# A change to a kernel

A Trainium2 kernel in raw Bass for eight cores. Each change is traced through the code before it is run; then its result is given, and at the end why.

## The inputs

From the reference program:

~~~python
kernel_name = 'mk_sandwich_d1_jaxref_1024_4cd6b0'
def setup_inputs(seed: int = 0):
    np.random.seed(seed)
    _w = jnp.asarray
    def _L0_attn_setup():
        import jax, jax.numpy as jnp
        import numpy as np
        B, N, QD = (4, 4096, 1024)
        HEADS, DIM_HEAD = (8, 64)
        HID = HEADS * DIM_HEAD
        SCALE = DIM_HEAD ** (-0.5)
        key = jax.random.key(seed)
        ks = jax.random.split(key, 6)
        s_in = 1.0 / np.sqrt(QD)
        s_h = 1.0 / np.sqrt(HID)
        return {'x': jax.random.normal(ks[0], (B, N, QD), dtype=jnp.float32), 'Wq': jax.random.uniform(ks[1], (QD, HID), jnp.float32, -s_in, s_in), 'Wk': jax.random.uniform(ks[2], (QD, HID), jnp.float32, -s_in, s_in), 'Wv': jax.random.uniform(ks[3], (QD, HID), jnp.float32, -s_in, s_in), 'Wo': jax.random.uniform(ks[4], (HID, QD), jnp.float32, -s_h, s_h), 'bo': jax.random.uniform(ks[5], (QD,), jnp.float32, -s_h, s_h)}
    _L0_attn_in = _L0_attn_setup()
    def _L0_ffn_setup():
        import jax, jax.numpy as jnp
        import numpy as np
        TOP_K = 2
        key = jax.random.key(seed)
        ks = jax.random.split(key, 8)
        B, S, D = (2, 2048, 1024)
        N_r, N_s = (16, 2)
        u = jax.random.normal(ks[0], (B, S, D), dtype=jnp.float32)
        centroids = jax.random.normal(ks[1], (N_r, D), dtype=jnp.float32)
        expert_biases = jnp.zeros((N_r,), dtype=jnp.float32)
        Wr = jax.random.normal(ks[2], (N_r, D, D), dtype=jnp.float32) * (1.0 / np.sqrt(D))
        br = jax.random.normal(ks[3], (N_r, D), dtype=jnp.float32) * 0.01
        Ws = jax.random.normal(ks[4], (N_s, D, D), dtype=jnp.float32) * (1.0 / np.sqrt(D))
        bs = jax.random.normal(ks[5], (N_s, D), dtype=jnp.float32) * 0.01
        return {'u': u, 'centroids': centroids, 'expert_biases': expert_biases, 'Wr': Wr, 'br': br, 'Ws': Ws, 'bs': bs}
    _L0_ffn_in = _L0_ffn_setup()
    _d = {
        "L0_attn_x": _L0_attn_in["x"],
        "L0_attn_Wq": _L0_attn_in["Wq"],
        "L0_attn_Wk": _L0_attn_in["Wk"],
        "L0_attn_Wv": _L0_attn_in["Wv"],
        "L0_attn_Wo": _L0_attn_in["Wo"],
        "L0_attn_bo": _L0_attn_in["bo"],
        "L0_ffn_centroids": _L0_ffn_in["centroids"],
        "L0_ffn_expert_biases": _L0_ffn_in["expert_biases"],
        "L0_ffn_Wr": _L0_ffn_in["Wr"],
        "L0_ffn_br": _L0_ffn_in["br"],
        "L0_ffn_Ws": _L0_ffn_in["Ws"],
        "L0_ffn_bs": _L0_ffn_in["bs"],
    }
    _x0 = _d["L0_attn_x"]
    _d["L0_attn_x"] = jax.random.normal(jax.random.fold_in(jax.random.key(seed), 1), (8, 4096, 1024), dtype=_x0.dtype)
    del _x0
    return _d
~~~

## The kernel

This version passes the check below. Parts that the changes do not touch are left out, as marked.

~~~python
from contextlib import contextmanager
import numpy as np
import ml_dtypes
import concourse.bass as bass
import concourse.mybir as mybir
from concourse.bass_utils import run_bass_kernel_spmd
F32 = mybir.dt.float32
BF16 = mybir.dt.bfloat16
U32 = mybir.dt.uint32
I32 = mybir.dt.int32
AF = mybir.ActivationFunctionType
ALU = mybir.AluOpType
AX = mybir.AxisListType
N_CORES = 8
NTOK = 4096
D = 1024
P = 128
NT = NTOK // P
NG = NT // 4
# ... lines 20 to 23 left out
NE = 16
NSH = 2
EPS = 1e-5
CAP = NTOK // P
NSLOT = 2 * NTOK // P + NE - 1
# ... lines 29 to 34 stand in the diff
class Queues:
    def __init__(self):
        self.lists = {k: [] for k in "PVAGS"}
        self.count = {}
        self.token = {}
# ... lines 40 to 42 left out
    def own(self, eng, fn):
        self.lists[eng].append((fn, None, 0))
    def put(self, eng, key, fn, chan=None, n=1):
        chan, step = (chan, 16 * n) if chan else (eng, 1)
        self.count[chan] = self.count.get(chan, 0) + step
        assert key not in self.token, key
        self.token[key] = (chan, self.count[chan])
        self.lists[eng].append((fn, chan, step))
    def wait(self, e, *key):
        chan, value = self.token[key]
        mark = (self.now, chan)
        if self.seen.get(mark, 0) < value:
            self.seen[mark] = value
            e.wait_ge(self.sem[chan], value)
    def emit(self, eng, e):
        self.now = eng
        for fn, chan, step in self.lists[eng]:
            done = fn(e)
            if chan is None:
                continue
            if chan != eng:
                for one in done:
                    one.then_inc(self.sem[chan], 16)
            else:
                if done is not None:
                    done.then_inc(self.sem[chan], 1)
@contextmanager
def from_table(nc, e, prefix, tab, row, cols):
    first = nc.next_id()
    regs = [e.alloc_register(f"row{row}_{c}_{first}") for c, _ in cols]
    for reg, (c, _) in zip(regs, cols):
# ... lines 74 to 82 left out
        e.free_register(bass.RegisterHandle(name=tmp.name, engine=tmp.engine))
def build_nc():
# ... lines 85 to 105 left out
    xd = internal("xd", [NE * NTOK, D], BF16)
    yr = internal("yr", [NSLOT * P, D], F32)
    gtd = internal("gtd", [NE + NSH, NTOK], BF16)
    size = 212736
    base, _ = nc.bump_sbuf(size, "left", align_bytes=128)
# ... lines 111 to 114 left out
    WB = 131072
# ... lines 116 to 126 left out
    upper = sq[:, P:2 * P]
    ones = sq[:, 2 * P:3 * P]
    rows3 = sq[:, 3 * P:4 * P]
    ct = const("ct", [P, 8 * NE], BF16)
    ebr = const("ebr", [P, NE], F32)
    cst = const("cst", [P, 80], F32)
    iota16 = cst[:, 0:16]
    ebase = cst[:, 16:32]
# ... lines 135 to 140 left out
    pos = const("pos", [P, 2 * NT], U32)
    gate = const("gate", [P, 2 * NT], F32)
# ... lines 143 to 146 left out
    eall = const("eall", [P, 2 * NT], F32)
# ... lines 148 to 165 left out
    s4 = const("s4", [P, 64], F32)
    mx = const("mx", [P, 32], F32)
    mi = const("mi", [P, 32], U32)
    d4 = const("d4", [P, 68], F32)
    e4 = const("e4", [P, 68], F32)
    mf = const("mf", [P, 8], F32)
    oh = [const(f"oh{i}", [P, 64], F32) for i in range(2)]
    Mc = const("Mc", [P, 80], BF16)
    M4 = const("M4", [P, 64], BF16)
    rt1 = const("rt1", [P, 64], F32)
    rt2 = const("rt2", [P, 64], F32)
    Gb = const("Gb", [P, 64], BF16)
    assert cur[0] - RO >= 2 * D
    sm4 = const("sm4", [P, 4], F32)
    posf = const("posf", [P, 8], F32)
    TM = (cur[0] + 127) // 128 * 128
# ... lines 182 to 208 left out
    ub = [at(f"ub{i}", [P, D], BF16, (WB + 16384 if i < 8 else TM + 4096 - 16384) + i * 2048) for i in range(NU)]
    uT = [at(f"uT{i}", [P, D], BF16, TM + i * 2048) for i in range(2)]
    gts = at("gts", [NE, 512], BF16, TM + 16384)
# ... lines 212 to 218 left out
    rr = [at(f"rr{i}", [P, D], F32, WB + (i * 4096 if i < 4 else 32768)) for i in range(5)]
    zo = [at(f"zo{i}", [P, D], F32, WB + 36864 + i * 4096) for i in range(2)]
    uT2 = [at(f"uT2_{i}", [P, D], BF16, WB + 45056 + i * 2048) for i in range(2)]
    gtx = [at(f"gtx{i}", [NE + NSH, NTOK // 4], BF16, V8 + i * 2048) for i in range(2)]
    acc = [at(f"acc{i}", [P, D], F32, TM + i * 4096) for i in range(3)]
    ub2 = [at(f"ub2_{i}", [P, D], BF16, (TM + 12288 if i < 2 else V8) + i * 2048) for i in range(4)]
    brx = at("brx", [NE + NSH, D], BF16, RO)
    assert TM + 17408 <= size, (TM, size)
    PA = nc.alloc_psum_tensor
    pa = [PA(f"pa{i}", [P, 1024], F32) for i in range(2)]
    pm = [pa[0][:, 0:512], pa[0][:, 512:1024], pa[1][:, 0:512], pa[1][:, 512:1024]]
# ... lines 230 to 237 stand in the diff
    class Ring:
        def __init__(self, n):
            self.n, self.users, self.rel = n, {}, []
        def take(self, key, release):
            k = len(self.rel)
            prev = self.rel[k - self.n] if k >= self.n else None
            self.rel.append(release)
            self.users[key] = (k % self.n, prev)
        def bank(self, key):
            return self.users[key][0]
        def free(self, e, key):
            prev = self.users[key][1]
            if prev is not None:
                wait(e, *prev)
    rT = Ring(2)
    rM = Ring(4)
    def setup():
        put("S", ("sq",), lambda e: [e.dma_start(out=sq[:], in_=sq_in[:])], "d_sq")
        for t in range(8):
            X(t)
        def v0(e):
            e.memset(epsc[:], EPS)
            e.memset(ones16[:], 1.0)
            e.memset(Mc[:], 0.0)
            return e.memset(ctx[:], 0.0)
        put("V", ("set",), v0)
        put("G", ("wk",), lambda e: (wait(e, "X", 0), [e.dma_start(out=wkb[:], in_=wk[:])])[-1], "d_wk")
        put("G", ("wv",), lambda e: (wait(e, "X", 3), [e.dma_start(out=wvb[:], in_=wv[:])])[-1], "d_wv")
        put("G", ("wq",), lambda e: (wait(e, "wk"), [e.dma_start(out=wqb[:], in_=wq[:])])[-1], "d_wq")
    def tables_in(g):
        if g == 1:
            put("S", ("bof",), lambda e: [e.dma_start(out=bof[:], in_=bo[:])], "d_bof")
            put("S", ("cst",), lambda e: [e.dma_start(out=cst[:], in_=cst_in[:])], "d_cst")
            put("S", ("ebr",), lambda e: [e.dma_start(out=ebr[:], in_=ebi[:])], "d_ebr")
            put("G", ("ct",), lambda e: [e.dma_start(out=ct[:], in_=cen[:])], "d_ct")
# ... lines 273 to 277 left out
    def X(t):
        def f(e):
            if t >= RES + 4:
                wait(e, "H", t - 4)
            if t >= 8:
                wait(e, "X", t - 8)
            if t == 4:
                wait(e, "wk")
            return [e.dma_start(out=xt(t)[:], in_=xin[t * P:(t + 1) * P, :])]
        put("S", ("X", t), f, f"d_x{t % 8}")
    def ST(t):
        g, i = divmod(t, 4)
        def f(e):
            wait(e, "X", t)
            if g >= 2:
                wait(e, "RS", g - 2)
            b = bn[t % 2]
            e.bn_stats(b[:, 0:6], xt(t)[:, 0:512])
            e.bn_stats(b[:, 6:12], xt(t)[:, 512:1024])
            e.drain()
            return e.bn_aggr(ag[g % 2][:, 2 * i:2 * i + 2], b[:, 0:12])
# ... lines 299 to 313 left out
        def f(e):
            wait(e, "RS", g)
            if t >= 2:
                wait(e, "TH", t - 2)
            return e.tensor_scalar(hb[t % 2][:], xt(t)[:], ag[g % 2][:, 2 * i:2 * i + 1],
                                   rs[g % 2][:, i:i + 1], ALU.subtract, ALU.mult)
        put("V", ("H", t), f)
    def TH(t):
        key = ("TH", t)
# ... lines 323 to 335 left out
        def f(e):
            wait(e, "TH", t)
            if g >= 2:
                wait(e, "Q", 4 * (g - 2) + 3)
            o = hT[g % 2][:].rearrange("p (k n) -> p k n", k=8)[:, :, i * P:(i + 1) * P]
            return e.copy(o, pT[rT.bank(("TH", t))][:].rearrange("p (k n) -> p k n", k=8))
        put("A", ("EH", t), f)
    def K(g, c):
        key = ("K", g, c)
# ... lines 345 to 369 left out
        def f(e):
            wait(e, "KM", g, c)
            if g >= 1:
                wait(e, "TK", g - 1, c)
            if g >= 2:
                wait(e, "EU", g - 2)
            return e.activation(ekT[c][:], pm[rM.bank(("K", g, c))], AF.Exp, bias=nmk[g % 2][:, c:c + 1],
                                accum_out=sgk[g % 2][:, c:c + 1])
        put("A", ("KE", g, c), f)
    def TK(g, c):
        def f(e):
            wait(e, "KE", g, c)
            if g >= 1:
                wait(e, "EK", g - 1, 1)
            for i in range(4):
                m = e.transpose(pK[i // 2][:, (i % 2) * 512 + c * P:(i % 2) * 512 + (c + 1) * P],
                                ekT[c][:, i * P:(i + 1) * P], eye)
            return m
        put("P", ("TK", g, c), f)
    def EK(g, h):
        def f(e):
            wait(e, "TK", g, 3)
            if g >= 1:
                wait(e, "E", g - 1)
            return e.copy(ek[h][:], pK[h])
# ... lines 395 to 397 left out
        key = ("V", t)
# ... lines 399 to 410 left out
        def f(e):
            wait(e, "V", t)
            if t >= 4:
                wait(e, "E", t // 4 - 1)
            return e.copy(vb[t % 4][:], pm[rM.bank(("V", t))])
        put("A", ("EV", t), f)
    def E(g):
        key = ("E", g)
# ... lines 419 to 433 left out
        def f(e):
            wait(e, "DK", g)
            wait(e, "EU", g - 1)
            return e.activation(alk[:], dmk[:], AF.Exp)
# ... lines 438 to 463 left out
        key = ("Q", t)
        rM.take(key, ("QS", t))
        def f(e):
            if g == 0:
                wait(e, "wq")
            rM.free(e, key)
            for k in range(8):
                m = e.matmul(pm[rM.bank(key)], hT[g % 2][:, k * 512 + i * P:k * 512 + (i + 1) * P],
                             wqb[:, k * HID:(k + 1) * HID], start=(k == 0), stop=(k == 7))
            return m
# ... lines 474 to 479 left out
        def f(e):
            wait(e, "Q", t)
            if t >= 2:
                wait(e, "QE", t - 2)
            b = pm[rM.bank(("Q", t))]
            e.tensor_reduce(nqm[t % 2][:].rearrange("p (h o) -> p h o", o=1), heads(b), AX.X, ALU.max, negate=True)
            e.drain()
            return e.tensor_tensor(heads(qs[t % 2][:]), heads(b), over(nqm[t % 2][:]), ALU.add)
        put("V", ("QS", t), f)
    def QE(t):
        def f(e):
            wait(e, "QS", t)
            if t >= 2:
                wait(e, "QN", t - 2)
            return e.activation(qe[t % 2][:], qs[t % 2][:], AF.Exp)
        put("A", ("QE", t), f)
    def QR(t):
        def f(e):
            wait(e, "QE", t)
            if t >= 2:
                wait(e, "QN", t - 2)
            e.tensor_reduce(qsm[t % 2][:].rearrange("p (h o) -> p h o", o=1), heads(qe[t % 2][:]), AX.X, ALU.add)
            e.drain()
            return e.reciprocal(rq[t % 2][:], qsm[t % 2][:])
        put("V", ("QR", t), f)
    def QN(t):
        def f(e):
            wait(e, "QR", t)
            if t >= 2:
                wait(e, "TQ", t - 2)
            return e.tensor_tensor(heads(qn[t % 2][:]), heads(qe[t % 2][:]), over(rq[t % 2][:]), ALU.mult)
        put("G", ("QN", t), f)
    def TQ(t):
        key = ("TQ", t)
        rT.take(key, ("EQ", t))
        def f(e):
            wait(e, "QN", t)
            rT.free(e, key)
            for c in range(4):
                m = e.transpose(pT[rT.bank(key)][:, c * P:(c + 1) * P], qn[t % 2][:, c * P:(c + 1) * P], eye)
            return m
        put("P", key, f)
    def EQ(t):
        def f(e):
            wait(e, "TQ", t)
            return e.copy(qT[t][:], pT[rT.bank(("TQ", t))][:, 0:512])
# ... lines 526 to 549 left out
        def f(e):
            if q >= 4:
                wait(e, "PS", q - 4)
            return [e.dma_start(out=stg[q % 4][:], in_=wr[n][:, c])]
# ... lines 554 to 556 left out
        def f(e):
            wait(e, "PL", q)
            return [e.dma_start(out=wbf[n][:, c], in_=stg[q % 4][:])]
# ... lines 560 to 707 left out
    def WO():
        def wo_f(e):
            wait(e, "K", NG - 1, 3)
            return [e.dma_start(out=wob[:], in_=wo[:])]
        put("G", ("wo",), wo_f, "d_wo")
    def TC():
        key = ("TC",)
        rT.take(key, ("EC",))
        def tc(e):
            wait(e, "EU", NG - 1)
# ... lines 718 to 722 left out
        put("V", ("EC",), lambda e: (wait(e, "TC"), e.tensor_copy(ctxT[:], pT[rT.bank(key)][:, 0:512]))[-1])
# ... lines 724 to 765 left out
    def X2(t):
        def f(e):
            wait(e, "Q", NT - 1)
            if t >= RES + 12:
                wait(e, "WSO", NG - 1)
            if t >= RES + 14:
                for q in range(4 * len(PRE) - 4, 4 * len(PRE)):
                    wait(e, "PS", q)
            return [e.dma_start(out=xh[t][:], in_=xin[t * P:(t + 1) * P, :])]
# ... lines 775 to 792 left out
    def S1(t):
        def f(e):
# ... lines 795 to 798 left out
            e.bn_stats(b[:, 0:6], pa[t % 2][:, 0:512])
            e.bn_stats(b[:, 6:12], pa[t % 2][:, 512:1024])
            e.drain()
            return e.bn_aggr(ag[t % 2][:, 0:2], b[:, 0:12])
        put("V", ("S1", t), f)
    def R1(t):
        def f(e):
            wait(e, "S1", t)
            if t >= 2:
                wait(e, "Y", t - 2)
            e.activation(lv[t % 2][:, 0:1], ag[t % 2][:, 1:2], AF.Ln, bias=epsc[:])
            e.drain()
            return e.activation(rs[t % 2][:, 0:1], lv[t % 2][:, 0:1], AF.Exp, scale=-0.5)
        put("A", ("R1", t), f)
    def Y(t):
        def f(e):
# ... lines 815 to 817 left out
            e.tensor_tensor(cA[:, t:t + 1], ag[t % 2][:, 0:1], rs[t % 2][:, 0:1], ALU.mult)
            e.scalar_tensor_tensor(xh[t][:], pa[t % 2][:], rs[t % 2][:, 0:1], xh[t][:], ALU.mult, ALU.add,
                                   accum_out=sml[t % 2][:, 0:1])
            e.drain()
            return e.tensor_scalar(nm2[:, t:t + 1], sml[t % 2][:, 0:1], -1.0 / D, None, ALU.mult)
        put("V", ("Y", t), f)
    def un(t):
        return ub[(t - NT + NU) % NU]
    def SQ(t):
# ... lines 827 to 833 stand in the diff
            e.activation(sml[t % 2][:, 2:3], sml[t % 2][:, 1:2], AF.Ln, bias=epsc[:], scale=1.0 / D)
            e.drain()
            m = e.activation(rs2[:, t:t + 1], sml[t % 2][:, 2:3], AF.Exp, scale=-0.5)
            if t % 2:
# ... lines 838 to 841 left out
    def U(t):
        def f(e):
            wait(e, "SQ", t)
            if t % 2:
                return e.tensor_scalar(un(t)[:], xh[t][:], nm2[:, t:t + 1], rs2[:, t:t + 1], ALU.add, ALU.mult)
            e.drain()
            return e.activation(un(t)[:], xh[t][:], AF.Identity, bias=nr2[:, t:t + 1], scale=rs2[:, t:t + 1])
        put("V" if t % 2 else "A", ("U", t), f)
    def TU(t):
        key = ("TU", t)
        rT.take(key, ("EU2", t))
        def f(e):
            wait(e, "U", t)
            rT.free(e, key)
            for k in range(8):
                m = e.transpose(pT[rT.bank(key)][:, k * P:(k + 1) * P], un(t)[:, k * P:(k + 1) * P], eye)
            return m
        put("P", key, f)
    def EU2(t):
        def f(e):
            wait(e, "TU", t)
            if t >= 2:
# ... lines 864 to 906 stand in the diff
        def f(e):
# ... lines 908 to 964 stand in the diff
        rT.take(key, ("EG", b))
# ... lines 966 to 1016 stand in the diff
                W(s + 1)
            if 0 <= s - 3 < NT:
# ... lines 1019 to 1035 stand in the diff
                R1(s)
                Y(s)
            if 0 <= s - 1 < NT:
# ... lines 1039 to 1048 stand in the diff
            if 24 + q < 4 * len(PRE):
                if odd:
                    PS(24 + q)
                else:
                    PL(24 + q)
# ... lines 1054 to 1056 left out
    def ZZ():
        def zz(e):
            wait(e, "W", 17)
            return e.memset(zero[:], 0.0)
# ... lines 1061 to 1068 stand in the diff
        S = s4[:, 32:48]
        A = s4[:, 48:64]
        B = d4[:, 0:16]
        off = d4[:, 16:32]
        tmp = d4[:, 32:48]
        sc = [mx[:, i:i + 1] for i in range(24)]
        big = xsT[0][:].bitcast(F32)
        tf = at("tf", [P, 8], F32, TM + 15488)
# ... lines 1077 to 1085 stand in the diff
                            thr32.rearrange("p (o c) -> p o c", o=1).to_broadcast([P, 16, 32]), ALU.is_gt)
            e.tensor_scalar(A, n16, pcol, None, ALU.add)
            dr()
            e.tensor_reduce(T.rearrange("p (a o) -> p a o", o=1), big.rearrange("p (a c) -> p a c", a=16), AX.X, ALU.add)
            e.tensor_tensor(tmp, A, ebase, ALU.add)
            dr()
            e.scalar_tensor_tensor(B, T, float(P), A, ALU.mult, ALU.is_le)
            dr()
            e.scalar_tensor_tensor(tmp, B, float(2 * NE * NTOK), tmp, ALU.mult, ALU.add)
# ... lines 1095 to 1097 left out
        def tb(e):
            wait(e, "ZX")
            dr = e.drain
            e.tensor_tensor_scan(S, ones16[:], T, 0.0, ALU.mult, ALU.add)
            dr()
            e.tensor_scalar(sc[21], S[:, 15:16], -1.0, pcol, ALU.add, ALU.min)
            e.tensor_scalar(sc[22], S[:, 15:16], -1.0, pcol, ALU.add, ALU.is_ge)
            dr()
            e.tensor_tensor(S, S, T, ALU.subtract)
            e.tensor_scalar(sc[18], sc[22], -3.0, 3.0, ALU.mult, ALU.add)
            e.tensor_scalar(sc[23], sc[21], -1.0, None, ALU.add)
# ... lines 1109 to 1111 left out
            e.tensor_scalar(tmp, iota16, -float(NTOK), None, ALU.mult)
            dr()
            e.reduce_sum(sc[0], A, axis=AX.X)
            e.reduce_sum(sc[1], B, axis=AX.X)
            e.scalar_tensor_tensor(off, S, float(P), tmp, ALU.mult, ALU.add)
            dr()
            e.tensor_tensor(tmp, A, S, ALU.mult)
            dr()
            e.reduce_max(sc[2], tmp, axis=AX.X)
            e.tensor_scalar(sc[3], sc[0], -1.0, None, ALU.add)
            e.tensor_tensor(sc[5], sc[0], sc[1], ALU.subtract)
            dr()
            e.tensor_tensor(sc[4], sc[21], sc[2], ALU.subtract)
            e.tensor_tensor(sc[6], sc[5], sc[22], ALU.mult)
            e.tensor_scalar(sc[7], sc[0], 15.0, None, ALU.is_le)
            e.tensor_scalar(sc[16], sc[0], 1.0, 16.0, ALU.add, ALU.min)
            dr()
            e.tensor_scalar(tf[:, 5:6], sc[3], float(CAP), sc[4], ALU.mult, ALU.add)
            e.tensor_tensor(sc[14], sc[6], sc[7], ALU.mult)
            e.tensor_tensor(tf[:, 1:2], sc[6], sc[0], ALU.mult)
# ... lines 1132 to 1134 left out
            e.reduce_sum(sc[10], A[:, 0:5], axis=AX.X)
            e.reduce_sum(sc[11], B[:, 0:5], axis=AX.X)
            e.tensor_tensor(sc[19], sc[14], sc[16], ALU.mult)
            dr()
            e.tensor_scalar(sc[12], sc[10], -3.0, sc[3], ALU.mult, ALU.add)
            e.tensor_scalar(tf[:, 3:4], sc[11], -3.0, sc[16], ALU.mult, ALU.add)
            e.tensor_scalar(sc[20], sc[19], PRE[-1] + 0.5, None, ALU.is_le)
            dr()
            e.scalar_tensor_tensor(sc[20], sc[19], NE - 0.5, sc[20], ALU.is_ge, ALU.add)
            dr()
            e.tensor_scalar(tf[:, 0:1], sc[12], sc[18], 3.0, ALU.add, ALU.min)
            e.tensor_tensor(tf[:, 4:5], sc[20], sc[19], ALU.mult)
            dr()
            e.tensor_tensor(tf[:, 2:3], sc[19], tf[:, 4:5], ALU.subtract)
# ... lines 1149 to 1161 stand in the diff
                out=xd[:], out_offset=bass.IndirectOffsetOnAxis(ap=zidx[:, n:n + 1], axis=0),
                in_=zero[:], in_offset=None, bounds_check=last_row[0], oob_is_err=False)]
        put("G", ("ZF", n), f, f"d_zf{n % 8}")
    def YP(n):
# ... lines 1166 to 1173 stand in the diff
                e.tensor_scalar(rt1[:], eall[:], float(c), off[:, c:c + 1], ALU.is_equal, ALU.mult)
                e.drain()
                m = e.tensor_tensor(yf[:], yf[:], rt1[:], ALU.add)
                e.drain()
            return m if n < 3 else e.tensor_copy(ypos[:], yf[:])
        put("V", ("YP", n), f)
    def LD0(n):
        def f(e):
# ... lines 1182 to 1188 stand in the diff
                for k in range(NE - 8, NE):
                    wait(e, "ZF", k)
            if n:
                for q in range(4 * n - 4, 4 * n):
# ... lines 1193 to 1195 left out
        put("G", ("LD0", n), f, f"d_v{n}" if n else "d_w0", 4)
    def loads_until(n):
        kind = [m for m in range(NE + 1) if (m in PRE or m == NE) == (n in PRE or n == NE)]
        return sum(m <= n and m % 3 == n % 3 for m in kind)
    def fetch(e, b, src, chan, part):
        for h in part:
            e.dma_start(out=wfull[:, b * WSZ + h * QTR:b * WSZ + (h + 1) * QTR],
                        in_=src[:, h * QTR:(h + 1) * QTR]).then_inc(Q.sem[f"{chan}{b}"], 16)
    def by_buffer(e, buf, one):
        with e.If_eq(buf, 0):
            one(0)
        with e.Else():
            with e.If_eq(buf, 1):
                one(1)
            with e.Else():
                one(2)
    def WL(j, h):
        def f(e):
            wait(e, "TB")
            wait(e, "MM2", j - 1)
            with from_table(nc, e, "Pool", tabi, j, ((2, NE - 1), (3, 2))) as ((reg, val), (buf, _)):
                with e.If_ne(reg, 0):
                    src = wr[bass.ds(val, 1), :, :].rearrange("a p c -> (a p) c")
                    by_buffer(e, buf, lambda b: fetch(e, b, src, "d_w", (2 * h, 2 * h + 1)))
        Q.own("G", f)
    def WH(j):
        def f(e):
            if j == 1:
                wait(e, "TB")
                for q in range(4 * len(PRE) - 4, 4 * len(PRE)):
                    wait(e, "PS", q)
                wait(e, "WSO", NG - 1)
            wait(e, "MM2", j - 1)
            with from_table(nc, e, "Pool", tabi, j, ((4, NE), (3, 2))) as ((reg, val), (buf, _)):
                with e.If_ne(reg, 0):
                    src = wbf[bass.ds(val, 1), :, :].rearrange("a p c -> (a p) c")
                    by_buffer(e, buf, lambda b: fetch(e, b, src, "d_v", range(4)))
        Q.own("G", f)
    xb = xd.rearrange("(b p) d -> b p d", p=P)
    def XL(j):
        def f(e):
# ... lines 1237 to 1244 stand in the diff
                wait(e, "TX2", j - 4)
            with from_table(nc, e, "SP", tabi, j, ((5, NE * CAP - 1),)) as ((_, block),):
                return [e.dma_start(out=xs[j % 4][:], in_=xb[bass.ds(block, 1), :, :].rearrange("a p d -> (a p) d"))]
        put("S", ("XL", j), f, f"d_xl{j % 4}")
    def TX2(j):
        key = ("TX2", j)
        rT.take(key, ("EX", j))
        def f(e):
            wait(e, "XL", j)
            rT.free(e, key)
            for k in range(8):
                m = e.transpose(pT[rT.bank(key)][:, k * P:(k + 1) * P], xs[j % 4][:, k * P:(k + 1) * P], eye)
            return m
        put("P", key, f)
    def EX(j):
        def f(e):
            wait(e, "TX2", j)
            if j < 2:
                wait(e, "TB")
            if j >= 2:
                wait(e, "MM2", j - 2)
            b = pT[rT.bank(("TX2", j))]
            if j % 2:
                return e.tensor_copy(xsT[1][:], b[:])
            return e.copy(xsT[0][:], b[:])
        put("V" if j % 2 else "A", ("EX", j), f)
    def MM2(j):
        def f(e, o):
            wait(e, "EX", j)
            if j == 0:
                wait(e, "TB")
                wait(e, "Y", NT - 1)
            if j >= 2:
                wait(e, "EO", j - 2, o)
            return None
        def both(e, b, first):
            with e.If_ne(first, 0):
                for n in range(b, min(NE, j + 1), 3):
                    with e.If_eq(first, n + 1):
                        e.wait_ge(Q.sem[f"d_v{b}" if n in PRE else f"d_w{b}"], 64 * loads_until(n))
            for o in range(2):
                for k in range(8):
                    c = b * WSZ + k * D + o * 512
                    m = e.matmul(pa[j % 2][:, o * 512:(o + 1) * 512], xsT[j % 2][:, k * P:(k + 1) * P],
                                 wfull[:, c:c + 512], start=(k == 0), stop=(k == 7))
                m.then_inc(Q.sem["P"], 1)
        def none(e):
            for o in range(2):
                e.matmul(pa[j % 2][:, o * 512:o * 512 + P], eye, eye, start=True, stop=True).then_inc(Q.sem["P"], 1)
        def f0(e):
            f(e, 0)
            f(e, 1)
            with from_table(nc, e, "PE", tabi, j, ((0, 3), (1, NE))) as ((buf, _), (first, _)):
# ... lines 1298 to 1307 left out
        Q.count["P"] = Q.count.get("P", 0) + 1
        Q.token[("MM1", j)] = ("P", Q.count["P"])
        put("P", ("MM2", j), f0)
    def EO(j, o):
        def f(e):
# ... lines 1313 to 1320 stand in the diff
            if o == 0:
                return e.copy(ro[j % 3][:, s], pa[j % 2][:, s])
            return e.tensor_copy(ro[j % 3][:, s], pa[j % 2][:, s])
        put("A" if o == 0 else "V", ("EO", j, o), f)
    def YS(j):
        def f(e):
            wait(e, "EO", j, 0)
            wait(e, "EO", j, 1)
            return [e.dma_start(out=yr[j * P:(j + 1) * P, :], in_=ro[j % 3][:])]
        put("S", ("YS", j), f, f"d_ys{j % 3}")
    def experts():
# ... lines 1332 to 1334 left out
        for n in range(4, NE):
# ... lines 1336 to 1341 left out
        for j in range(NSLOT):
            if j + 4 < NSLOT:
                XL(j + 4)
            if j + 1 < NSLOT:
                TX2(j + 1)
                EX(j + 1)
            MM2(j)
# ... lines 1349 to 1357 stand in the diff
                WH(j + 1)
            if j >= 1:
                WL(j, 1)
    def BR():
        def brx_f(e):
            wait(e, "YP", 3)
            return [e.dma_start(out=brx[0:NE, :], in_=brr[:])]
        put("G", ("BRX",), brx_f, "d_brx")
        put("G", ("BSX",), lambda e: [e.dma_start(out=brx[NE:NE + NSH, :], in_=bss[:])], "d_bsx")
    def slots_done(e):
        wait(e, "MM2", NSLOT - 1)
# ... lines 1369 to 1375 stand in the diff
                wait(e, "SH", 8 * (c - 1) - 1)
            return [e.dma_start(out=gtx[c % 2][:], in_=gtd[:, c * (NTOK // 4):(c + 1) * (NTOK // 4)])]
        put("S", ("GTX", c), f, f"d_gtx{c % 2}")
    def UR(t):
        def f(e):
# ... lines 1381 to 1391 left out
            return e.tensor_scalar(ub2[t % 4][:], xh[t][:], nm2[:, t:t + 1], rs2[:, t:t + 1], ALU.add, ALU.mult)
        put("V" if t % 2 else "A", ("UR", t), f)
    def TS(t):
        key = ("TS", t)
        rT.take(key, ("ES", t))
        def f(e):
            wait(e, "UR", t)
            rT.free(e, key)
            for k in range(8):
                m = e.transpose(pT[rT.bank(key)][:, k * P:(k + 1) * P], ub2[t % 4][:, k * P:(k + 1) * P], eye)
            return m
        put("P", key, f)
    def ES(t):
        def f(e):
            wait(e, "TS", t)
            if t == 0:
                slots_done(e)
            if t >= 2:
                wait(e, "SH", t - 2)
            return e.activation(uT2[t % 2][:], pT[rT.bank(("TS", t))][:], AF.Copy, scale=0.5)
        put("A", ("ES", t), f)
    def SH(t):
        def f(e):
            wait(e, "ES", t)
            if t == 0:
                e.wait_ge(Q.sem["d_v1"], 64 * loads_until(NE))
# ... lines 1418 to 1425 left out
            for o in range(2):
                b = pa[t % 2][:, o * 512:(o + 1) * 512]
# ... lines 1428 to 1436 left out
    def RG(t, k):
        n = 2 * t + k
        def f(e):
            if n == 0:
                slots_done(e)
                for j in range(NSLOT - 3, NSLOT):
# ... lines 1443 to 1464 stand in the diff
            wait(e, "RG", t, 1)
# ... lines 1466 to 1472 stand in the diff
        put("V", ("C2", t), g)
    def RF(t):
        def f(e):
            wait(e, "C2", t)
# ... lines 1477 to 1479 left out
            e.activation(pkf[:], acc[t % 3][:], AF.Square, bias=s[:, 1:2], accum_out=s[:, 2:3])
# ... lines 1481 to 1483 left out
            return e.activation(s[:, 4:5], s[:, 3:4], AF.Exp, scale=-0.5)
        put("A", ("RF", t), f)
    def BF(t):
        def g(e):
# ... lines 1488 to 1491 left out
            return e.tensor_scalar(fb[t % 2][:, 0:1], s[:, 1:2], s[:, 4:5], cA[:, t:t + 1], ALU.mult, ALU.subtract)
        put("V", ("BF", t), g)
    def Z(t):
        def f(e):
            wait(e, "BF", t)
            if t >= 2:
                wait(e, "OUT", t - 2)
            return e.activation(zo[t % 2][:], xh[t][:], AF.Identity, bias=fb[t % 2][:, 0:1])
        put("A", ("Z", t), f)
    def O(t):
        def g(e):
            wait(e, "Z", t)
            return e.scalar_tensor_tensor(zo[t % 2][:], acc[t % 3][:], sml[t % 2][:, 4:5], zo[t % 2][:],
                                          ALU.mult, ALU.add)
# ... lines 1506 to 1554 left out
        def f(e):
            wait(e, "set")
            return e.memset(hv[:], 0.5)
# ... lines 1558 to 1573 left out
    with nc.Block() as block:
        @block.sync
        def _(e):
            Q.emit("S", e)
        @block.gpsimd
        def _(e):
# ... lines 1580 to 1584 left out
        def _(e):
            Q.emit("P", e)
        @block.vector
        def _(e):
            Q.emit("V", e)
        @block.scalar
        def _(e):
# ... lines 1592 to 1638 left out
~~~

## The check

Each version is built for the chip and then run in the instruction-level simulator with its race detector on. The run must end, and the outputs must be finite and agree with the reference within bounds. A version can fail by a data race, a semaphore race, a deadlock, NaN or inf, wrong values, a read of memory that it has not written, or a refusal by the build. The simulator fills memory that was never written with NaN and refuses most reads of bytes that still belong to an earlier tile.

## Change 1, to the kernel above

~~~diff
--- before.py
+++ after.py
@@ -29,6 +29,8 @@
 NU = 13
 RES = 13
 PRE = range(1, 9)
+BATCHES = [(4 * b, 4) for b in range(7)] + [(28, 2), (30, 2)]
+NB = len(BATCHES)
 QTR = 2 * D
 WSZ = 8 * D
 HALF = WSZ // 2
@@ -230,8 +232,7 @@
     pT = [PA(f"pT{i}", [P, 1024], BF16) for i in range(2)]
     pkf = PA("pkf", [P, 1024], F32)
     pK = [pkf[:, i * 512:(i + 1) * 512].bitcast(BF16) for i in range(2)]
-    psr = pkf[:, 0:512]
-    prk = pkf[:, 512:1024]
+    n16p = pkf[:, NB % 2 * 512 + 128:NB % 2 * 512 + 144]
     last_row = []
     Q = Queues()
     put, wait = Q.put, Q.wait
@@ -827,7 +828,7 @@
         def f(e):
             wait(e, "Y", t)
             if t >= NU:
-                wait(e, "SCAT", (t - NU) // 4)
+                wait(e, "SCAT", batch_of[t - NU])
                 wait(e, "TU", t - NU)
             e.activation(un(t)[:], xh[t][:], AF.Square, bias=nm2[:, t:t + 1], accum_out=sml[t % 2][:, 1:2])
             e.drain()
@@ -864,43 +865,54 @@
                 wait(e, "SC", t - 2)
             return e.copy(uT[t % 2][:], pT[rT.bank(("TU", t))][:])
         put("A", ("EU2", t), f)
+    batch_of = [b for b, (_, w) in enumerate(BATCHES) for _ in range(w)]
+    def col(t, k):
+        t0, w = BATCHES[batch_of[t]]
+        return 2 * t0 + k * w + t - t0
+    def scores(b):
+        return pkf[:, b % 2 * 512:b % 2 * 512 + 16 * BATCHES[b][1]]
+    def counts(b):
+        return pkf[:, b % 2 * 512 + 64:b % 2 * 512 + 64 + 16 * BATCHES[b][1]]
     def SC(t):
-        b, i = divmod(t, 4)
+        b = batch_of[t]
+        i = t - BATCHES[b][0]
         def f(e):
             wait(e, "EU2", t)
             if t == 0:
                 wait(e, "ct")
-            if b >= 1 and i == 0:
-                wait(e, "RA", b - 1)
+            if b >= 2 and i == 0:
+                wait(e, "RC", b - 2)
             for k in range(8):
-                m = e.matmul(psr[:, i * 16:(i + 1) * 16], uT[t % 2][:, k * P:(k + 1) * P],
+                m = e.matmul(scores(b)[:, i * 16:(i + 1) * 16], uT[t % 2][:, k * P:(k + 1) * P],
                              ct[:, k * NE:(k + 1) * NE], start=(k == 0), stop=(k == 7))
             return m
         put("P", ("SC", t), f)
-    def g4(ap):
-        return ap.rearrange("p (i c) -> p i c", i=4)
-    def bc(ap):
-        return ap.rearrange("p (i o) -> p i o", o=1).to_broadcast([P, 4, 16])
-    def bt(ap):
-        return ap.rearrange("p (o c) -> p o c", o=1).to_broadcast([P, 4, 16])
+    def gw(ap, w):
+        return ap.rearrange("p (i c) -> p i c", i=w)
+    def bc(ap, w):
+        return ap.rearrange("p (i o) -> p i o", o=1).to_broadcast([P, w, 16])
+    def bt(ap, w):
+        return ap.rearrange("p (o c) -> p o c", o=1).to_broadcast([P, w, 16])
     def RA(b):
-        def f(e):
-            wait(e, "SC", 4 * b + 3)
+        t0, w = BATCHES[b]
+        def f(e):
+            wait(e, "SC", t0 + w - 1)
             if b == 0:
                 wait(e, "ebr")
                 wait(e, "cst")
             if b >= 1:
                 wait(e, "RX", b - 1)
-            e.tensor_tensor(g4(s4[:]), g4(psr[:, 0:64]), bt(ebr[:]), ALU.add)
-            e.drain()
-            for i in range(4):
+            s = s4[:, 0:16 * w]
+            e.tensor_tensor(gw(s, w), gw(scores(b), w), bt(ebr[:], w), ALU.add)
+            e.drain()
+            for i in range(w):
                 e.max(mx[:, 8 * i:8 * i + 8], s4[:, 16 * i:16 * i + 16])
             e.drain()
-            for i in range(4):
+            for i in range(w):
                 e.max_index(mi[:, 8 * i:8 * i + 8], mx[:, 8 * i:8 * i + 8], s4[:, 16 * i:16 * i + 16])
-            m3 = g4(mx[:])
-            dd = g4(d4[:])
-            e.tensor_tensor(dd[:, :, 0:16], g4(s4[:]), m3[:, :, 0:1].to_broadcast([P, 4, 16]), ALU.subtract)
+            m3 = gw(mx[:, 0:8 * w], w)
+            dd = gw(d4[:, 0:17 * w], w)
+            e.tensor_tensor(dd[:, :, 0:16], gw(s, w), m3[:, :, 0:1].to_broadcast([P, w, 16]), ALU.subtract)
             return e.tensor_tensor(dd[:, :, 16:17], m3[:, :, 1:2], m3[:, :, 0:1], ALU.subtract)
         put("V", ("RA", b), f)
     def RX(b):
@@ -908,57 +920,65 @@
             wait(e, "RA", b)
             if b >= 1:
                 wait(e, "RW", b - 1)
-            return e.activation(e4[:], d4[:], AF.Exp)
+            n = 17 * BATCHES[b][1]
+            return e.activation(e4[:, 0:n], d4[:, 0:n], AF.Exp)
         put("A", ("RX", b), f)
     def RB(b):
+        w = BATCHES[b][1]
+        before = BATCHES[b - 1][1] if b else 4
         def f(e):
             wait(e, "RA", b)
             if b >= 1:
                 wait(e, "RK", b - 1)
                 wait(e, "RC", b - 1)
-            e.tensor_copy(g4(mf[:]), g4(mi[:])[:, :, 0:2])
-            e.drain()
-            mff = g4(mf[:])
+            mff = gw(mf[:, 0:2 * w], w)
+            e.tensor_copy(mff, gw(mi[:, 0:8 * w], w)[:, :, 0:2])
+            e.drain()
             for k in range(2):
-                e.tensor_tensor(g4(oh[k][:]), bt(iota16), mff[:, :, k:k + 1].to_broadcast([P, 4, 16]), ALU.is_equal)
-            e.drain()
-            e.tensor_tensor(M4[:], oh[0][:], oh[1][:], ALU.add)
-            e.tensor_copy(Mc[:, 0:16], Mc[:, 64:80])
-            e.drain()
-            for i in range(4):
+                e.tensor_tensor(gw(oh[k][:, 0:16 * w], w), bt(iota16, w), mff[:, :, k:k + 1].to_broadcast([P, w, 16]),
+                                ALU.is_equal)
+            e.drain()
+            e.tensor_tensor(M4[:, 0:16 * w], oh[0][:, 0:16 * w], oh[1][:, 0:16 * w], ALU.add)
+            e.tensor_copy(Mc[:, 0:16], Mc[:, 16 * before:16 * (before + 1)])
+            e.drain()
+            for i in range(w):
                 m = e.tensor_tensor(Mc[:, 16 * (i + 1):16 * (i + 2)], Mc[:, 16 * i:16 * (i + 1)],
                                     M4[:, 16 * i:16 * (i + 1)], ALU.add)
-                if i < 3:
+                if i < w - 1:
                     e.drain()
             return m
         put("V", ("RB", b), f)
     def RW(b):
+        t0, w = BATCHES[b]
         def f(e):
             wait(e, "RX", b)
             wait(e, "RB", b)
             if b >= 1:
                 wait(e, "TG", b - 1)
-            e.tensor_reduce(sm4[:].rearrange("p (i o) -> p i o", o=1), g4(e4[:])[:, :, 0:16], AX.X, ALU.add)
-            e.drain()
-            gg = gate[:, 8 * b:8 * b + 8].rearrange("p (k i) -> p k i", k=2)
-            e.reciprocal(gate[:, 8 * b:8 * b + 4], sm4[:])
-            e.drain()
-            e.tensor_tensor(gate[:, 8 * b + 4:8 * b + 8].rearrange("p (i o) -> p i o", o=1),
-                            gate[:, 8 * b:8 * b + 4].rearrange("p (i o) -> p i o", o=1),
-                            g4(e4[:])[:, :, 16:17], ALU.mult)
-            e.drain()
-            e.tensor_tensor(g4(rt1[:]), g4(oh[0][:]), bc(gate[:, 8 * b:8 * b + 4]), ALU.mult)
-            e.tensor_tensor(g4(rt2[:]), g4(oh[1][:]), bc(gate[:, 8 * b + 4:8 * b + 8]), ALU.mult)
-            e.drain()
-            return e.tensor_tensor(Gb[:], rt1[:], rt2[:], ALU.add)
+            ex = gw(e4[:, 0:17 * w], w)
+            g0 = gate[:, 2 * t0:2 * t0 + w]
+            g1 = gate[:, 2 * t0 + w:2 * t0 + 2 * w]
+            e.tensor_reduce(sm4[:, 0:w].rearrange("p (i o) -> p i o", o=1), ex[:, :, 0:16], AX.X, ALU.add)
+            e.drain()
+            e.reciprocal(g0, sm4[:, 0:w])
+            e.drain()
+            e.tensor_tensor(g1.rearrange("p (i o) -> p i o", o=1), g0.rearrange("p (i o) -> p i o", o=1),
+                            ex[:, :, 16:17], ALU.mult)
+            e.drain()
+            n = 16 * w
+            e.tensor_tensor(gw(rt1[:, 0:n], w), gw(oh[0][:, 0:n], w), bc(g0, w), ALU.mult)
+            e.tensor_tensor(gw(rt2[:, 0:n], w), gw(oh[1][:, 0:n], w), bc(g1, w), ALU.mult)
+            e.drain()
+            return e.tensor_tensor(Gb[:, 0:n], rt1[:, 0:n], rt2[:, 0:n], ALU.add)
         put("V", ("RW", b), f)
     def RK(b):
+        n = 16 * BATCHES[b][1]
         def f(e):
             wait(e, "RB", b)
             if b >= 1:
                 wait(e, "RC", b - 1)
-            e.matmul(prk[:, 0:64], upper, M4[:], start=True, stop=False)
-            return e.matmul(prk[:, 0:64], ones, Mc[:, 0:64], start=False, stop=True)
+            e.matmul(counts(b), upper, M4[:, 0:n], start=True, stop=False)
+            return e.matmul(counts(b), ones, Mc[:, 0:n], start=False, stop=True)
         put("P", ("RK", b), f)
     def TG(b):
         key = ("TG", b)
@@ -966,51 +986,76 @@
         def f(e):
             wait(e, "RW", b)
             rT.free(e, key)
-            for i in range(4):
+            for i in range(BATCHES[b][1]):
                 m = e.transpose(pT[rT.bank(key)][0:NE, i * P:(i + 1) * P], Gb[:, i * 16:(i + 1) * 16], eye)
             return m
         put("P", key, f)
     def EG(b):
+        t0, w = BATCHES[b]
         def f(e):
             wait(e, "TG", b)
             if b >= 1:
                 wait(e, "GD", b - 1)
-            return e.copy(gts[:], pT[rT.bank(("TG", b))][0:NE, 0:512])
+            return e.copy(gts[:, 0:w * P], pT[rT.bank(("TG", b))][0:NE, 0:w * P])
         put("A", ("EG", b), f)
         def g(e):
             wait(e, "EG", b)
-            return [e.dma_start(out=gtd[0:NE, b * 512:(b + 1) * 512], in_=gts[:])]
+            return [e.dma_start(out=gtd[0:NE, t0 * P:(t0 + w) * P], in_=gts[:, 0:w * P])]
         put("S", ("GD", b), g, "d_gd")
     def RC(b):
+        t0, w = BATCHES[b]
         def f(e):
             wait(e, "RK", b)
-            e.tensor_tensor(g4(s4[:]), g4(prk[:, 0:64]), bt(ebase), ALU.add)
-            e.drain()
-            e.tensor_tensor(rt1[:], s4[:], oh[0][:], ALU.mult)
-            e.tensor_tensor(rt2[:], s4[:], oh[1][:], ALU.mult)
-            e.drain()
-            e.tensor_reduce(posf[:, 0:4].rearrange("p (i o) -> p i o", o=1), g4(rt1[:]), AX.X, ALU.add)
-            e.tensor_reduce(posf[:, 4:8].rearrange("p (i o) -> p i o", o=1), g4(rt2[:]), AX.X, ALU.add)
-            e.tensor_copy(eall[:, 8 * b:8 * b + 8].rearrange("p (k i) -> p k i", k=2), mf[:].rearrange("p (i k) -> p k i", k=2))
-            e.drain()
-            return e.tensor_copy(pos[:, 8 * b:8 * b + 8], posf[:])
+            n = 16 * w
+            e.tensor_tensor(gw(s4[:, 0:n], w), gw(counts(b), w), bt(ebase, w), ALU.add)
+            e.drain()
+            e.tensor_tensor(rt1[:, 0:n], s4[:, 0:n], oh[0][:, 0:n], ALU.mult)
+            e.tensor_tensor(rt2[:, 0:n], s4[:, 0:n], oh[1][:, 0:n], ALU.mult)
+            e.drain()
+            e.tensor_reduce(posf[:, 0:w].rearrange("p (i o) -> p i o", o=1), gw(rt1[:, 0:n], w), AX.X, ALU.add)
+            e.tensor_reduce(posf[:, w:2 * w].rearrange("p (i o) -> p i o", o=1), gw(rt2[:, 0:n], w), AX.X, ALU.add)
+            e.tensor_copy(eall[:, 2 * t0:2 * (t0 + w)].rearrange("p (k i) -> p k i", k=2),
+                          mf[:, 0:2 * w].rearrange("p (i k) -> p k i", k=2))
+            e.drain()
+            return e.tensor_copy(pos[:, 2 * t0:2 * (t0 + w)], posf[:, 0:2 * w])
         put("V", ("RC", b), f)
-    def SCAT(b):
-        def f(e):
-            wait(e, "RC", b)
-            wait(e, "U", 4 * b + 2)
-            wait(e, "U", 4 * b + 3)
-            if b >= 2:
-                wait(e, "SCAT", b - 2)
+    def SCAT(b, part=None):
+        t0, w = BATCHES[b]
+        def f(e):
+            if not part:
+                wait(e, "RC", b)
+                wait(e, "U", t0 + w - 2)
+                wait(e, "U", t0 + w - 1)
+                if b >= 2:
+                    wait(e, "SCAT", b - 2)
+            else:
+                wait(e, "S1", min(NT - 1, t0 + w + 5 + part))
             return [e.indirect_dma_start(
-                out=xd[:], out_offset=bass.IndirectOffsetOnAxis(ap=pos[:, 8 * b + 4 * k + i:8 * b + 4 * k + i + 1], axis=0),
-                in_=un(4 * b + i)[:], in_offset=None,
-                bounds_check=last_row[0], oob_is_err=False) for i in range(4) for k in range(2)]
-        put("G", ("SCAT", b), f, f"d_sc{b % 2}", 8)
+                out=xd[:], out_offset=bass.IndirectOffsetOnAxis(ap=pos[:, col(t, k):col(t, k) + 1], axis=0),
+                in_=un(t)[:], in_offset=None,
+                bounds_check=last_row[0], oob_is_err=False)
+                for t in (range(t0, t0 + w) if part is None else (t0 + part,)) for k in range(2)]
+        if part is None or part == w - 1:
+            key = ("SCAT", b)
+        else:
+            key = ("SCAT", b, part)
+        put("G", key, f, f"d_sc{b % 2}", 2 * w if part is None else 2)
     def second_pass():
-        for s in range(NT + 7):
-            b, i = divmod(s - 7, 4)
-            router = 0 <= b < NG
+        plan = {}
+        for b, (t0, w) in enumerate(BATCHES):
+            done = t0 + w + 3
+            late = b >= NB - 3
+            steps = (0, 1, 1, 2) if b == NB - 3 else (0, 0, 0, 1) if late else (0, 1, 2, 3)
+            for one, i in zip((RA, RB, RC, RW), steps):
+                if one is not RW or b < NB - 1:
+                    plan.setdefault(done + i, []).append((one, b))
+            if late:
+                plan[done + steps[2]].append((SCAT, b))
+            else:
+                for i in range(w):
+                    plan.setdefault(done + 2 + i, []).append((SCAT, b, i))
+        for s in range(NT + 4):
+            todo = sorted(plan.get(s, []), key=lambda p: p[0] is not RW)
             if 0 <= s - 2 < NT:
                 TU(s - 2)
             if s + 1 < NT:
@@ -1019,17 +1064,12 @@
                 SC(s - 3)
             if s < NT:
                 S1(s)
-            if router and i == 0:
-                RA(b)
-            if router and i == 1:
-                RB(b)
-                RK(b)
-            if router and i == 2:
-                RC(b)
-                SCAT(b)
-            if router and i == 3 and b < NG - 1:
-                RW(b)
-                TG(b)
+            for one, *which in todo:
+                one(*which)
+                if one is RB:
+                    RK(*which)
+                if one is RW:
+                    TG(*which)
             if 0 <= s - 1 < NT:
                 SQ(s - 1)
             if s < NT:
@@ -1039,10 +1079,11 @@
                 U(s - 1)
             if 0 <= s - 2 < NT:
                 EU2(s - 2)
-            if router and i == 0:
-                RX(b)
-            if router and i == 3 and b < NG - 1:
-                EG(b)
+            for one, *which in todo:
+                if one is RA:
+                    RX(*which)
+                if one is RW:
+                    EG(*which)
             if 0 <= s - 3 and RES + s - 3 < NT:
                 X2(RES + s - 3)
             q, odd = divmod(s, 2)
@@ -1061,8 +1102,10 @@
         put("V", ("ZZ",), zz)
     def tables():
         def cn(e):
-            wait(e, "RB", NG - 1)
-            return e.matmul(psr[:, 128:144], ones, Mc[:, 64:80], start=True, stop=True)
+            wait(e, "RB", NB - 1)
+            wait(e, "RC", NB - 2)
+            w = BATCHES[-1][1]
+            return e.matmul(n16p, ones, Mc[:, 16 * w:16 * (w + 1)], start=True, stop=True)
         put("P", ("CN",), cn)
         n16 = s4[:, 0:16]
         T = s4[:, 16:32]
@@ -1077,9 +1120,9 @@
         def zx(e):
             wait(e, "CN")
             wait(e, "SC", NT - 1)
-            wait(e, "RX", NG - 1)
+            wait(e, "RX", NB - 1)
             dr = e.drain
-            e.tensor_copy(n16, psr[:, 128:144])
+            e.tensor_copy(n16, n16p)
             dr()
             e.tensor_tensor(big.rearrange("p (a c) -> p a c", a=16),
                             n16.rearrange("p (a o) -> p a o", o=1).to_broadcast([P, 16, 32]),
@@ -1149,13 +1192,12 @@
             dr()
             return e.tensor_copy(tabi[:], tf[:, 0:6])
         put("V", ("TB",), tb)
-        RW(NG - 1)
-        TG(NG - 1)
-        EG(NG - 1)
     def ZF(n):
         def f(e):
             wait(e, "ZX")
             wait(e, "ZZ")
+            if n == 1:
+                wait(e, "TB")
             if n >= 8:
                 wait(e, "ZF", n - 8)
             return [e.indirect_dma_start(
@@ -1166,8 +1208,8 @@
         off = d4[:, 16:32]
         def f(e):
             if n == 0:
-                wait(e, "GD", NG - 1)
-                wait(e, "TG", NG - 1)
+                wait(e, "GD", NB - 1)
+                wait(e, "TG", NB - 1)
                 e.tensor_copy(yf[:], pos[:])
                 e.drain()
             for c in range(4 * n, 4 * n + 4):
@@ -1182,7 +1224,7 @@
             if n == 0:
                 wait(e, "W", 15)
             if n == 1:
-                wait(e, "SCAT", NG - 2)
+                wait(e, "SCAT", batch_of[NT - 6])
                 wait(e, "TU", NT - 6)
             if n == 2:
                 wait(e, "W", NT - 1)
@@ -1237,8 +1279,8 @@
             if j == 0:
                 wait(e, "TB")
                 wait(e, "W", NT - 1)
-                wait(e, "SCAT", NG - 2)
-                wait(e, "SCAT", NG - 1)
+                wait(e, "SCAT", NB - 2)
+                wait(e, "SCAT", NB - 1)
             if j < NE:
                 wait(e, "ZF", j)
             if j >= 4:
@@ -1313,8 +1355,8 @@
             wait(e, "MM1" if o == 0 else "MM2", j)
             if j < 3:
                 wait(e, "TB")
-                wait(e, "SCAT", NG - 2)
-                wait(e, "SCAT", NG - 1)
+                wait(e, "SCAT", NB - 2)
+                wait(e, "SCAT", NB - 1)
             else:
                 wait(e, "YS", j - 3)
             s = slice(o * 512, (o + 1) * 512)
@@ -1349,9 +1391,13 @@
             EO(j, 0)
             EO(j, 1)
             YS(j)
-            if 4 <= j < 8:
-                YP(j - 4)
-            if j == 8:
+            if j == 1:
+                RW(NB - 1)
+                TG(NB - 1)
+                EG(NB - 1)
+            if 5 <= j < 9:
+                YP(j - 5)
+            if j == 9:
                 BR()
             if j + 1 < NSLOT:
                 WL(j + 1, 0)
@@ -1369,7 +1415,7 @@
     def GT(c):
         def f(e):
             if c == 0:
-                wait(e, "GD", NG - 1)
+                wait(e, "GD", NB - 1)
                 wait(e, "HD")
                 slots_done(e)
             if c >= 2:
@@ -1443,22 +1489,20 @@
                     wait(e, "YS", j)
             if n >= 5:
                 wait(e, "C2" if (n - 5) % 2 else "C1", (n - 5) // 2)
-            b, i = divmod(t, 4)
-            c = 8 * b + 4 * k + i
+            c = col(t, k)
             return [e.indirect_dma_start(
                 out=rr[n % 5][:], out_offset=None, in_=yr[:],
                 in_offset=bass.IndirectOffsetOnAxis(ap=ypos[:, c:c + 1], axis=0),
                 bounds_check=last_row[1], oob_is_err=False)]
         put("G", ("RG", t, k), f, f"d_rg{n % 5}")
     def CC(t):
-        b, i = divmod(t, 4)
         a = acc[t % 3]
         def f(e):
             wait(e, "SH", t)
             wait(e, "RG", t, 0)
             if t >= 3:
                 wait(e, "O", t - 3)
-            return e.scalar_tensor_tensor(a[:], rr[2 * t % 5][:], gate[:, 8 * b + i:8 * b + i + 1], pa[t % 2][:],
+            return e.scalar_tensor_tensor(a[:], rr[2 * t % 5][:], gate[:, col(t, 0):col(t, 0) + 1], pa[t % 2][:],
                                           ALU.mult, ALU.add)
         put("V", ("C1", t), f)
         def g(e):
@@ -1466,7 +1510,7 @@
             wait(e, "C1", t)
             if t >= 2:
                 wait(e, "RF", t - 2)
-            e.scalar_tensor_tensor(a[:], rr[(2 * t + 1) % 5][:], gate[:, 8 * b + 4 + i:8 * b + 5 + i],
+            e.scalar_tensor_tensor(a[:], rr[(2 * t + 1) % 5][:], gate[:, col(t, 1):col(t, 1) + 1],
                                    a[:], ALU.mult, ALU.add, accum_out=sml[t % 2][:, 0:1])
             e.drain()
             return e.tensor_scalar(sml[t % 2][:, 1:2], sml[t % 2][:, 0:1], -1.0 / D, None, ALU.mult)
~~~

### Trace

1. The hunks in order.
   - `BATCHES` = seven batches of 4, then (28,2) and (30,2); `NB` = 9.
   - `psr`/`prk` are replaced by `n16p` = pkf[:, 512+128 : 512+144], since 9 % 2 = 1.
   - SQ waits `SCAT, batch_of[t-NU]`.
   - SC, RA, RX, RB, RW, RK, TG, EG and RC take width w. Scores and counts of batch b share pkf half b % 2, at columns 0..63 and 64..127.
   - SCAT is split into parts on `d_sc0/1`.
   - `second_pass` uses a plan and has NT+4 steps.
   - `cn`, `zx`, YP, LD0, XL, EO, GT, RG and CC are re-indexed, and ZF(1) gains a wait for `TB`. RW/TG/EG of the last batch move to slot j == 1, and YP moves to j = 5..8.

2. The plan, with `done = t0+w+3`.
   - b=0: done 7. RA 7, RB 8, RC 9, RW 10; SCAT parts at 9, 10, 11, 12.
   - b=5: done 27. RA 27, RB 28, RC 29, RW 30; SCAT 29..32.
   - b=6 is NB-3: done 31. RA 31, RB 32, RC 32, RW 33, SCAT at 31+1 = 32.
   - b=7: done 33. RA, RB, RC at 33, RW 34, SCAT 33.
   - b=8: done 35. RA, RB, RC at 35, SCAT 35, no RW.
   - `range(36)` reaches 35. `plan[done+steps[2]]` exists because RC was added there. All keys are emitted.

3. Does a token get looked up before it is put? Waits resolve at emit time, after every put, so only queue order matters. Sorting puts RW first within a step. At s=33 the list is RW(6), RA(7), RB(7), RC(7), SCAT(7). RB(7) overwrites `oh`, `mf` and RW(6) reads `oh`, so RW(6) precedes RB(7) on Vector. At step 11 the order is RW(0) at 10, RA(1) at 11, RB(1) at 12. At s=31, RA(6) follows RW(5) at 30. For b=8, RW(8) comes later, in slot 1.

4. PE order and cycles at s=33. TU(31) is emitted; SC(30) comes before the todo, then RW(6) with TG(6), RA(7), RB(7) with RK(7), RC(7). RA(7) needs SC(29), emitted at s=32. TG(6) on PE waits for RW(6), which needs RX(6) on Activation (step 31), RB(6) and TG(5). RK(7) waits for RB(7), which waits for RA(7), which waits for RX(6). All are earlier. RX(7) is put on Activation after the Vector items, waiting for RA(7) and RW(6). That closes.

5. s=35: SC(32) is not emitted. RA(8) needs SC(31), emitted at s=34. RA(8) waits for RX(7), which waits for RA(7) and RW(6). RB(8) waits for RK(7) and RC(7). RX(8) waits for RW(7), put at s=34. No cycle shows.

6. SC waits on buffer reuse. SC(t0 of b) waits for RC(b-2). Batch 2 starts with SC(8) at s=11, and RC(0) is at s=9. Batch 7: SC(28) at s=31 waits for RC(5) at 29. Batch 8: SC(30) at s=33 waits for RC(6) at 32, where RK(6) is also put at 32. RC(6) waits on RK(6), before SC(30) on PE. That closes against deadlock.

7. PSUM banks of pkf. pkf is [P,1024] F32, two 2 KiB banks: half 0 and half 1. Does PE write a half while Vector reads it? RA(b) reads scores(b) in half b % 2. PE writes in that half are SC of b (awaited), RK(b), and SC of b+2 (waits RC(b)). RK(b) waits for RB(b), which follows `wait(e, "RA", b)`. RC(b) reads after RK(b), and no PE write to that half follows until SC(b+2).
   - Batch 0 and 1 first writes: K-phase users of pkf, `pK` in EK, were evacuated by Activation. The old code waited on EU2(0) and `ct` in SC(0) too, but half 1 was first touched by RK(0), which waits for RB(0). Now SC(4), at s=7, is the first toucher of half 1. `EK(g,1)` reads pK[1] on Activation. SC(4) waits for EU2(4), an Activation instruction queued after EK(NG-1,1), and the in-order engine token passes its value. That closes it.

8. `start` flags in one bank. SC of one batch starts groups one after another, each complete. RK opens with start=True in the same bank after all the batch's scores are complete, clearing only bits. The next SC(b+2) is after RC. Between `e.matmul(counts(b), upper…)` and its stop, the pair is adjacent, so no clearing occurs. Scores data survive the clearing, and RA(b) has read them anyway.

9. `cn` writes n16p in half 1. Half-1 readers are odd batches: RC(7), waited by `wait(e,"RC",NB-2)`. Batch 8 uses half 0: RC(8) reads half 0 and does not meet the write. `zx` reads half 1 after CN. Its neighbour PE writes in half 1: none follow (`wait SC NT-1` stays). Later `RF` writes pkf by Activation, whose C2 chain is after slots.
   Mc for the total: `Mc[:, 16*w:16*(w+1)]` with w=2 is columns 32..47, written by RB(8). RB(7), w=2, `before`=4 copies Mc[64:80]; RB(8) has before=2 and copies 32:48. At w=2 the destination 0..15 is disjoint. RB(0) copies 64:80 from the zeroed Mc. Good.

10. Overwrites of s4. RA(b+1) writes s4 and RC(b) writes it, both on Vector, in order. RA(7) at 33 is after RC(6) at 32. `zx` writes s4[0:16] after RC(8). mx and mi are read by RB(b): RA(6) at 31 is after RB(5) at 28. RC(b) reads `mf`, `oh`, before RB(b+1). rt1 is shared by RC and RW, all Vector. Are consecutive Vector instructions separated? RC(8) begins with a matmul wait; RW(6) ends writing Gb, and RA(7) writes s4. Write rt1 in RC(b) then write again in RW(b): WAW with PE waits or drains between. RC(7) directly after RB(7) waits RK(7), which waits RB(7), so ordered.

11. d4 under the moved last RW. tables() uses d4 as B, off, tmp, and `zx` waits RX(8), the reader. RW(8) reads e4, oh, gate, rt1, rt2 and sm4, and writes Gb; the e4 it reads is written by RX(8). Do the tables touch rt1, oh or e4? Printed lines use s4, d4, mx, big and tf. YP writes rt1 at j≥5 on Vector after RW(8), at j=1, and waits TG(8). sm4 and Gb are untouched by printed expert lines. The moved RW is after Vector's EO(1,1).
    SBUF aliases: gts sits at TM+16384, 1024 bytes, to TM+17408. Does ro, xsT, or xs overlap gts? EG(8) used to run before the experts; now it writes gts during slot 1, with GD(8) reading it. The placements of xs, xsT, ro, ypos and zero are in left-out lines 182-218. acc covers TM..TM+12288 and ub2 TM+12288..TM+16384, so printed late tiles stop at TM+16384. `tf` is at TM+15488. Nothing printed covers gts.

12. rT ring with TG(8) moved. At j=1, order on PE: TX2(2), MM2(1), then TG(8), then TX2(3) at j=2. take order is creation order, TG(8) between TX2(2) and TX2(3). TG frees TX2(1)'s bank, waiting EX(1); TX2(3) waits EX(2); TX2(4) waits EG(8). EG(8) is on Activation after EO(1,0), EX(2). RW(8) on Vector waits TG(7), past. TG(8) on PE waits RW(8), which is Vector after EO(1,1), which waits MM2(1), earlier on PE. GD(8) on SP waits EG(8), behind YS(1). XL(5) precedes it. XL(6) sits behind GD(8), needing TX2(2). No cycle.
    MM2's token: `put("P", ("MM2"...), f0)` plus the count; TG's count increments in order on P, consistent.

13. SCAT parts: semaphore counts. Four parts of n=2 add 32 each; total 128 as before. Part 0 of batch b on d_sc{b%2} lacks a wait for SCAT(b-2) and for RC(b), U. It waits only `S1, min(31, t0+w+5+part)`. For b=0 part 0: S1(9). Vector order at s=9: S1(9) is put before the todo's RC(0). Thus S1(9) completing does not imply RC(0) done! RC(0) is put at s=done+2=9, after S1(9). t0+w+5 = 9. So part 0 waits S1(9), a Vector token preceding RC(0), and reads pos.

14. Is the count right? done=7; SCAT part 0 emitted at s=9. S1(9) token precedes RC(0) in the V queue. `if s < NT: S1(s)` stands before `for one, *which in todo`. But the expression is `t0 + w + 5 + part` = 0+4+5+0 = 9. Nothing else in that branch waits RC. Does the gpsimd queue hold another wait before it? Pool's earlier own items: some of their lines are left out. 15. Correction to 13 and 14. The test is `if not part`, and part 0 satisfies it. So part 0 waits RC(b), both U tokens and SCAT(b-2). Parts 1..3 follow on Pool's queue behind those waits, already satisfied for the issuing engine. Their S1 wait only paces. `part is None` then still selects the single token t0+part.

16. Does the pacing deadlock? SCAT(0) part 3 waits S1(12); SQ(13), first reuser, is at step 14. SCAT(1) ends with S1(16), SQ(17) is at step 18. SCAT(4) ends with S1(28), SQ(29) is at step 30. SCAT(5): 30, 31, then the clamp to 31. No cycle shows. Semaphore d_sc: each batch adds 8×16 = 128 (64 for the small ones), and the next user of that channel waits for the full count first.

17. Reuse of `ub` by expert buffers. XL(0) and EO wait SCAT 7 and 8, one per channel; SCAT(7) required SCAT(5), SCAT(8) required SCAT(6). LD0(1) waits SCAT(batch_of[26]) = 6, and slots 0..7 hold t=19..26. Batch 5 is covered if SCAT(7) precedes it on Pool, whose placement is in a left-out line; the old index was also 6.

18. Columns. col(t,k) for t=31: t0=30, w=2, 60+2k+1 = 61, 63. RC writes 60..63 as k-major, RW writes gates 60..61 and 62..63. For t=5: 8+4k+1, as before. Gates of batch 8 are written on Vector before C1 and by name.

19. Weighing. The riskiest new access is the sharing of one pkf bank by scores and counts, closed by `wait(e, "RC", b - 2)` and by `wait(e,"RC",NB-2)` in `cn`. Next is the deferred RW/EG of batch 8, closed by Vector order, the ring entries, and the GD and TG waits in YP and GT. The remaining doubt is overlays in left-out lines. The forecast is that the version passes.

Verdict before the run: it passes the check (chance of passing: 83 in 100).

### Result

The version passed the check. It also gave the right result on a Trainium2 chip.

## Why change 1 passed

A near version failed with a data race:

~~~text
PsumBankConflict: PSUM bank conflict (core 0): DVE READ(pkf) and the earlier PE WRITE(pkf) both use PSUM bank 6, partitions 0-31, and nothing orders them: the earlier instruction is PE instruction #1598 and engine DVE is only synchronized with PE instructions through #1572.
Prior Instruction I-17465 :  PE Matmult out=[dt.float32@pkf_set+64:[[1024, 128], [1, 16]]] in=[dt.bfloat16@ct_76_set+112:[[128, 128], [1, 16]], dt.bfloat16@uT0_217_set+896:[[1024, 128], [1, 128]]] start_tensor_calc=False stop_tensor_calc=True tile_size=(128, 128) tile_position=(0, 0)  update:S[s_P]++1
[cut]
~~~

From that version to this one:

~~~diff
--- before.py
+++ after.py
@@ -233,6 +233,5 @@
     pkf = PA("pkf", [P, 1024], F32)
     pK = [pkf[:, i * 512:(i + 1) * 512].bitcast(BF16) for i in range(2)]
-    psr = pkf[:, 0:512]
-    prk = pkf[:, 512:1024]
+    n16p = pkf[:, NB % 2 * 512 + 128:NB % 2 * 512 + 144]
     last_row = []
     Q = Queues()
@@ -872,5 +871,7 @@
         return 2 * t0 + k * w + t - t0
     def scores(b):
-        return psr[:, b % 2 * 64:b % 2 * 64 + 16 * BATCHES[b][1]]
+        return pkf[:, b % 2 * 512:b % 2 * 512 + 16 * BATCHES[b][1]]
+    def counts(b):
+        return pkf[:, b % 2 * 512 + 64:b % 2 * 512 + 64 + 16 * BATCHES[b][1]]
     def SC(t):
         b = batch_of[t]
@@ -881,5 +882,5 @@
                 wait(e, "ct")
             if b >= 2 and i == 0:
-                wait(e, "RA", b - 2)
+                wait(e, "RC", b - 2)
             for k in range(8):
                 m = e.matmul(scores(b)[:, i * 16:(i + 1) * 16], uT[t % 2][:, k * P:(k + 1) * P],
@@ -977,6 +978,6 @@
             if b >= 1:
                 wait(e, "RC", b - 1)
-            e.matmul(prk[:, 0:n], upper, M4[:, 0:n], start=True, stop=False)
-            return e.matmul(prk[:, 0:n], ones, Mc[:, 0:n], start=False, stop=True)
+            e.matmul(counts(b), upper, M4[:, 0:n], start=True, stop=False)
+            return e.matmul(counts(b), ones, Mc[:, 0:n], start=False, stop=True)
         put("P", ("RK", b), f)
     def TG(b):
@@ -1007,5 +1008,5 @@
             wait(e, "RK", b)
             n = 16 * w
-            e.tensor_tensor(gw(s4[:, 0:n], w), gw(prk[:, 0:n], w), bt(ebase, w), ALU.add)
+            e.tensor_tensor(gw(s4[:, 0:n], w), gw(counts(b), w), bt(ebase, w), ALU.add)
             e.drain()
             e.tensor_tensor(rt1[:, 0:n], s4[:, 0:n], oh[0][:, 0:n], ALU.mult)
@@ -1103,6 +1104,7 @@
         def cn(e):
             wait(e, "RB", NB - 1)
+            wait(e, "RC", NB - 2)
             w = BATCHES[-1][1]
-            return e.matmul(psr[:, 128:144], ones, Mc[:, 16 * w:16 * (w + 1)], start=True, stop=True)
+            return e.matmul(n16p, ones, Mc[:, 16 * w:16 * (w + 1)], start=True, stop=True)
         put("P", ("CN",), cn)
         n16 = s4[:, 0:16]
@@ -1121,5 +1123,5 @@
             wait(e, "RX", NB - 1)
             dr = e.drain
-            e.tensor_copy(n16, psr[:, 128:144])
+            e.tensor_copy(n16, n16p)
             dr()
             e.tensor_tensor(big.rearrange("p (a c) -> p a c", a=16),
~~~

The easiest break is a PSUM bank shared by a PE write and a Vector read. `scores(b)` and `counts(b)` both lie in pkf half `b % 2 * 512`, so neighbouring batches use different 2 KiB banks. In the half of batch b, PE writes after SC(b) are RK(b), which waits for RB(b), queued on Vector behind RA(b), and then SC of b+2, held by `wait(e, "RC", b - 2)`. CN writes half 1 after `wait(e, "RC", NB - 2)`, that is RC(7), while RC(8) reads half 0.

The near version kept both batches' scores in `psr`, one bank, at `b % 2 * 64`, and waited only for `"RA", b - 2`. SC of an odd batch could therefore write column 64 while Vector still read the even batch's columns. The message shows this: a PE write at `pkf_set+64`, instruction #1598, in bank 6, with Vector synchronized only through #1572. It does not name the reading instruction; RA of the preceding batch is likely. The columns are disjoint, but the message and the Trainium skill's PSUM page both count by bank and partitions, not by address. The earlier passing kernel used one bank too, protected by `wait(e, "RA", b - 1)`.

The trace in hindsight. The forecast was right. Step 7 decided it, by asking which PE writes reach the half that Vector reads; step 9 did the same for CN. Steps 13 and 14 are false in what they say of part 0's waits: "lacks a wait for SCAT(b-2) and for RC(b), U" and "Nothing else in that branch waits RC". Part 0 satisfies `if not part`, so it waits for RC(b), both U tokens and, from b = 2, SCAT(b-2); step 15 corrects both. Step 10 is wrong that RB(b) reads `mx`: its first copy reads only `mi`, and `mx` is read inside RA(b); the Vector order it relies on still holds. Step 17 rested on the unprinted place of LD0(1) for batch 5, and step 11 on unprinted overlays for gts. The passes on the simulator and the chip showed no fault from either, without proving the order in the unseen lines.

To carry over. When PSUM scratch is double-buffered so that PE may run a batch ahead of Vector, check that the two buffers lie in different banks (or at least different 32-partition quadrants), and that every other PE write into each bank and quadrant waits for the last Vector reader there.
